# A change to a kernel

A Trainium2 kernel in Tile. Each change is traced through the code before it is run; then its result is given, and at the end why.

## The inputs

From the reference program:

~~~python
kernel_name = 'mk_gnn_resnorm_d1_gnn_r8_2b60a8'
~~~

The reference program's inputs, by name, type and shape:

~~~text
x: float32 [1250, 512]
src: int32 [40000]
dst: int32 [40000]
edge_attr_3: float32 [40000, 3]
edge_weight: float32 [40000]
L0_gnn_W1: float32 [128, 128]
L0_gnn_b1: float32 [128]
L0_gnn_W2: float32 [20, 384]
L0_gnn_b2: float32 [384]
L0_gnn_W3: float32 [128, 384]
L0_gnn_b3: float32 [384]
L0_gnn_U: float32 [128, 128]
L0_gnn_V: float32 [128, 128]
L0_gnn_Wu1: float32 [256, 128]
L0_gnn_bu1: float32 [128]
L0_gnn_Wu2: float32 [128, 384]
L0_gnn_bu2: float32 [384]
~~~

## The kernel

This version passes the check below. Parts that the changes do not touch are left out, as marked.

~~~python
import itertools
import math
from contextlib import ExitStack
import numpy as np
import concourse.bass as bass
import concourse.tile as tile
from concourse import mybir
from concourse._compat import with_exitstack
F32 = mybir.dt.float32
F16 = mybir.dt.float16
BF16 = mybir.dt.bfloat16
F32R = mybir.dt.float32r
# ... lines 13 to 16 left out
PSUM = bass.MemoryType.PSUM
P = 128
C = 128
V = 3 * C
R_CUT = 1.4415
N_RBF = 20
# ... lines 23 to 26 left out
FEAT = 32
BIAS_ROWS = 65
CARRY = 4
CHUNK = 512
TPC = CHUNK // P
CPG = 4
SHARE = 16
MARGIN = 8
WIN = SHARE + 2 * MARGIN
GSPAN = CPG * SHARE
# ... lines 37 to 39 left out
PARTS = 5
PACK = 4096.0
REC = 8
GROUP = 4
# ... lines 44 to 71 left out
):
    nc = tc.nc
    n_nodes, width = x.shape
    n_edges = src.shape[0]
    NB = -(-n_nodes // P)
    tail = n_nodes - (NB - 1) * P
    NCH = -(-n_edges // CHUNK)
    NGR = -(-NCH // CPG)
    NCP = NGR * CPG
    sh = Shared()
    sh.x, sh.src, sh.dst, sh.edge_attr, sh.edge_weight, sh.out = (
        x, src, dst, edge_attr, edge_weight, out,
    )
    sh.n_nodes, sh.width, sh.n_edges, sh.NB, sh.tail = n_nodes, width, n_edges, NB, tail
    sh.NCH, sh.NGR, sh.NCP = NCH, NGR, NCP
    const = ctx.enter_context(tc.tile_pool(name="const", bufs=1))
    fields = ctx.enter_context(tc.tile_pool(name="fields", bufs=1))
    sh.counts = fields.tile([P, NB, NGR * GSPAN + REACH - GSPAN], F16, name="counts")
    edges = sh.counts.rearrange("s a n -> s (a n)")[:NCP, : 10 * CHUNK].bitcast(F32)
    sh.att_r, sh.src_r, sh.wgt_r = (
        edges[:, a * CHUNK : (a + n) * CHUNK] for a, n in ((0, 3), (3, 1), (4, 1))
    )
    front_scope = ctx.enter_context(ExitStack())
    front = front_scope.enter_context(tc.tile_pool(name="front", bufs=1))
# ... lines 96 to 108 left out
    def numbers(shape, pattern, base, step, name):
        t = const.tile(shape, F32, name=name)
        nc.gpsimd.iota(
            t, pattern=pattern, base=base, channel_multiplier=step,
# ... lines 113 to 115 left out
    def load(engine, ap, shape, name):
        t = const.tile(shape, F32, name=name)
# ... lines 118 to 123 left out
    sh.nodes = const.tile([P, NB * width], F32, name="nodes")
    sh.xt = sh.nodes.rearrange("p (b f) -> p b f", f=width)
# ... lines 126 to 129 left out
    assert all(0 <= inside - (SHARE * c - MARGIN) < WIN for c in range(full, NCP))
# ... lines 131 to 136 left out
    size = CPG * (V + 2 * C)
    sh.more = const.tile([P, 3 * size], F32, name="more")
    sh.rooms = [
        t[:, k * size : (k + 1) * size].rearrange("p (t f) -> p t f", t=CPG)
# ... lines 141 to 147 left out
    load_all_nodes(nc.scalar, slice(V, width))
    nc.scalar.activation(warm, warm, AF.Silu)
    load_all_nodes(nc.gpsimd, slice(0, V))
    sh.w1_sb = load(nc.sync, w1, [C, C], "w1_sb")
    sh.b1_sb = load(nc.sync, b1.rearrange("(p o) -> p o", o=1), [C, 1], "b1_sb")
    first_last = slice(0, 3, 2)
    three = bias_f.rearrange("(r q) f -> r q f", q=32)[:, 0, :]
    nc.sync.dma_start(three[:, :V], b3.rearrange("(o f) -> o f", o=1).to_broadcast([3, V]))
    sh.w3_sb = load(nc.sync, w3, [C, V], "w3_sb")
    load_edges(dst_r, dst)
    for h in range(2):
        nc.sync.dma_start(
            three[:, V + h * C : V + (h + 1) * C],
            bu2.rearrange("(h o c) -> h o c", o=1, c=C)[2 * h].to_broadcast([3, C]),
# ... lines 162 to 167 left out
    sh.ones_r = const.tile([BIAS_ROWS, P], BF16, name="ones_r")
# ... lines 169 to 173 left out
    w2_sb = const.tile([P, V + CARRY], F32)
    nc.vector.memset(w2_sb, 0.0)
# ... lines 176 to 180 left out
    for i in range(GROUP):
        nc.gpsimd.dma_start(w2_sb[i * FEAT : i * FEAT + N_RBF, :V], w2)
        nc.gpsimd.dma_start(
            w2_sb[i * FEAT + N_RBF : i * FEAT + N_RBF + 1, :V], b2.rearrange("(o f) -> o f", o=1)
        )
    sh.w2_sb = w2_sb
    sh.b3, sh.bu2 = b3, bu2
    sh.number = const.tile([P, 2 * P], F16, name="number")
    nc.gpsimd.iota(
        sh.number, pattern=[[1, 2 * P]], base=0, channel_multiplier=0,
        allow_small_or_imprecise_dtypes=True,
    )
    sh.basis = const.tile([P, TPC * CPG, FEAT], F32, name="basis")
    nc.gpsimd.memset(sh.basis[:, :, N_RBF:], 0.0)
    nc.gpsimd.memset(sh.basis[:, :, N_RBF], 1.0)
    sh.node_x = const.tile([P, width], F32, name="node_x")
    nc.gpsimd.memset(sh.node_x, 0.0)
    sh.ones, sh.ident, sh.lane, sh.part, sh.half_n = ones, ident, lane, part, half_n
    sh.carried = fields.tile([P, NGR, TPC * CPG, CARRY], F32, name="carried")
    sh.attr, sh.local = sh.carried[:, :, :, :3], sh.carried[:, :, :, 3]
    sh.weight = fields.tile([P, NGR, TPC * CPG], F32, name="weight")
    sh.src_i = fields.tile([P, NGR, TPC * CPG], I32, name="src_i")
    sh.src_f = fields.tile([P, NGR, TPC * CPG], F32, name="src_f")
    sh.table1 = tc.dram_tile([NB * P, V + 2 * C], F32, name="table1")
    sh.table2 = tc.dram_tile([NB * P, width], F32, name="table2")
    def by_tile(ps, t, col, per, to, bufs=2):
# ... lines 207 to 210 left out
        nc.scalar.copy(
            to.rearrange("p g (i j) -> p i g j", i=TPC),
            tp[:, :, :NCP].rearrange("p i (g j) -> p i g j", j=CPG),
        )
    sh.by_tile = by_tile
    sh.h_t = const.tile([C, NB * P], F32, name="h_t")
    by_block = sh.h_t.rearrange("c (b p) -> c b p", p=P)
    def turn_s(blocks):
# ... lines 219 to 223 left out
        nc.scalar.copy(s_t[:, :n], tp[:, :n])
        return s_t[:, :n]
    def inner_layer(s_t, blocks):
        step = blocks[1] - blocks[0]
        hp = ps_front.tile([C, 4 * P], F32, name="pp", bufs=4)[:, : len(blocks) * P]
        nc.tensor.matmul(hp, sh.w1_sb, s_t, start=True, stop=True)
        nc.scalar.activation(
            by_block[:, blocks[0] : blocks[-1] + 1 : step, :],
            hp.rearrange("c (b p) -> c b p", p=P), AF.Silu, bias=sh.b1_sb,
        )
    sh.bias = const.tile([BIAS_ROWS, V + 2 * C], BF16, name="bias")
# ... lines 235 to 255 left out
    assert NB == 10
# ... lines 257 to 279 left out
    sh.sel = const.tile([P, 2, P], F32, name="sel")
    for k in range(2):
        nc.vector.tensor_scalar(sh.sel[:, k, :], lane, place[:, k : k + 1], None, op0=ALU.is_equal)
    nc.vector.tensor_scalar(w2_sb[:, V:], lane[:, :CARRY], own, None, op0=ALU.is_equal)
# ... lines 284 to 286 left out
    ends = front.tile([NCP, 2], F32)
    nc.vector.tensor_reduce(ends[:, 0:1], local_r, AX.X, ALU.min)
    make_rows((2,))
    inner_layer(next_s, (5, 6, 7, 8))
    nc.vector.tensor_reduce(ends[:, 1:2], local_r, AX.X, ALU.max)
    misses = front.tile([NCP, 1], F32)
    nc.vector.tensor_scalar(ends[:, 1:2], ends[:, 1:2], float(WIN - 1), None, op0=ALU.is_gt)
    nc.vector.scalar_tensor_tensor(
        misses, ends[:, 0:1], 0.0, ends[:, 1:2], op0=ALU.is_lt, op1=ALU.max
# ... lines 296 to 305 left out
    nc.vector.tensor_scalar(sh.src_r, sh.src_r.bitcast(I32), float(MARGIN), None, op0=ALU.add)
# ... lines 307 to 312 left out
    sh.u_sb = load(nc.sync, u, [C, C], "u_sb")
    sh.v_sb = load(nc.sync, v, [C, C], "v_sb")
    sh.wu1_sb = load(nc.sync, wu1.rearrange("(h p) f -> p h f", p=C), [C, 2, C], "wu1_sb")
    sh.bu1_sb = load(nc.sync, bu1.rearrange("(p o) -> p o", o=1), [C, 1], "bu1_sb")
    sh.wu2_sb = load(
        nc.sync, wu2.rearrange("p (h c) -> p h c", c=C)[:, first_last, :], [C, 2, C], "wu2_sb"
    )
# ... lines 320 to 331 left out
def load_nodes(engine, sh, to, first, end, cols, at=0):
# ... lines 333 to 342 left out
def turns(nc, rbf, r, half_n, n):
# ... lines 344 to 346 left out
    nc.vector.tensor_mul(
        turn[:, :, :N_RBF],
        ratio[:, :, None].to_broadcast([P, n, N_RBF]),
        half_n[:, None, :].to_broadcast([P, n, N_RBF]),
# ... lines 351 to 360 left out
def damp(nc, rbf, r, wave, basis, n):
# ... lines 362 to 367 left out
    nc.vector.tensor_mul(
        basis[:, :, :N_RBF],
        wave[:, :, :N_RBF],
        cut[:, :, None].to_broadcast([P, n, N_RBF]),
    )
def second_table(tc, sh):
    nc = tc.nc
    NB, width, x1, ident = sh.NB, sh.width, sh.x1, sh.ident
    with tc.tile_pool(name="upd1", bufs=1) as one, tc.tile_pool(
        name="upd2", bufs=1
    ) as two, tc.tile_pool(name="ps_upd", bufs=1, space=PSUM) as ps_upd:
        vu = one.tile([P, NB, V], F32)
        vv = one.tile([P, NB, V], F32)
        s_t, length = (
            sh.more[:, first : first + NB * P].rearrange("p (b n) -> p b n", b=NB)
            for first in (NB * width, NB * (width + P))
        )
        for b in range(NB):
# ... lines 386 to 390 left out
            nc.scalar.copy(s_t[:, b, :], tp[:, 3, :])
# ... lines 392 to 399 left out
            nc.scalar.copy(vu[:, b, :], vu_p.rearrange("p i c -> p (i c)"))
# ... lines 401 to 406 left out
            nc.scalar.copy(vv[:, b, :], vv_flat)
# ... lines 408 to 413 left out
        for b in range(NB):
# ... lines 415 to 430 left out
            row = two.tile([P, width], F32)
            nc.vector.tensor_mul(
                row[:, :V].rearrange("p (c k) -> p c k", k=3),
                vu[:, b, :].rearrange("p (c k) -> p c k", k=3),
                s13[:, 0, :, None].to_broadcast([P, C, 3]),
# ... lines 436 to 459 left out
def first_table(tc, sh):
    nc = tc.nc
    NB = sh.NB
    with tc.tile_pool(name="node1", bufs=1) as one, tc.tile_pool(
        name="node2", bufs=2
    ) as two, tc.tile_pool(name="ps_node", bufs=2, space=PSUM) as ps_node:
# ... lines 466 to 482 left out
def table_row(nc, sh, pp, b, row):
    nc.scalar.copy(row[:, V:], pp[:, C:])
    nc.vector.tensor_mul(
        row[:, :V].rearrange("p (k c) -> p k c", k=3),
        sh.xt[:, b, :V].rearrange("p (c k) -> p k c", k=3),
        pp[:, None, :C].to_broadcast([P, 3, C]),
    )
    nc.sync.dma_start(sh.table1[b * P : (b + 1) * P, :], row)
def windowed(tc, sh):
    nc = tc.nc
    NB, NGR, NCH, width = sh.NB, sh.NGR, sh.NCH, sh.width
# ... lines 494 to 496 left out
    BANK = 512
    EPG = TPC * CPG
    CASTS = 2
    FADES = 4
    assert NP == PARTS * LOW and P == 2 * GSPAN and WIN == 2 * SHARE and NGR == 2 * NB
    assert NB * width == 2 * CPG * (V + 2 * C)
    assert LOW == 2 * P and PARTS * REACH <= BANK and sh.n_nodes + MARGIN <= NP
    def lanes(g, i, j):
        c = g * CPG + j
# ... lines 506 to 509 left out
    batches = [(g, i) for g in range(NGR) for i in range(TPC) if lanes(g, i, 0)]
    NT = len(batches)
    def tiles(g, i):
        return [j for j in range(CPG) if lanes(g, i, j)]
    def runs(g, i):
        out = []
        for j in tiles(g, i):
# ... lines 517 to 520 left out
        return [(slice(js[0], js[-1] + 1), len(js), lanes(g, i, js[0])) for js in out]
    def group_rows(g):
        return max(j + 1 for j in range(CPG) if lanes(g, 0, j)) * WIN
    def last_tile(g, j):
        return max(i for i in range(TPC) if lanes(g, i, j))
    resid = tc.dram_tile([NP, width], F32, name="resid")
    spilled = tc.dram_tile([(NB + 2) * P, width], F32, name="spilled")
    counts = sh.counts
    by_group = counts.rearrange("s (p h) n -> s h p n", h=2)
    with tc.tile_pool(name="msg", bufs=4) as pool, tc.tile_pool(
        name="rbf", bufs=1
    ) as rbf, tc.manual_schedule(), ExitStack() as banks:
        number = sh.number
        turn = pool.tile([P, 2, EPG, N_RBF], F32, name="turn", bufs=1)
        upper, lower = (
            pool.tile([P, NB, width], F32R, name=name, bufs=1) for name in ("upper", "lower")
# ... lines 537 to 569 left out
        def split_sources(step):
            if step == 0:
                floors(part, LOW)
                nc.vector.scalar_tensor_tensor(
                    column, part[:, :, None].to_broadcast([P, NE, 2]), float(WIN),
                    sh.local.rearrange("p g t -> p (g t)")[:, :, None].to_broadcast([P, NE, 2]),
# ... lines 576 to 589 left out
        sums = {1: pool.tile([P, width], F32, name="sums_1", bufs=2)}
        def work():
            return ps_work.tile([P, BANK], F32, name="work")
        rows_of, msgs, onehots, turned, hots, spread = {}, {}, {}, {}, {}, {}
# ... lines 594 to 596 left out
        def gather(t, behind=None):
            g, i = batches[t]
            rows_t = next(rooms)
            for j in tiles(g, i):
                n = lanes(g, i, j)
                got = nc.gpsimd.indirect_dma_start(
# ... lines 603 to 605 left out
                    in_offset=bass.IndirectOffsetOnAxis(
                        ap=sh.src_i[:n, g, i * CPG + j : i * CPG + j + 1], axis=0
                    ),
                )
                if behind is not None and j == 0:
                    tc.add_manual_dep(
                        got.ins, behind.ins.name, sync,
                        reason="so that rows come while PE is ahead of DVE",
# ... lines 614 to 616 left out
        def make_turns(g, n, part):
            shape = [P, n, EPG, N_RBF]
            args = turn[:, :n].rearrange("p g t n -> p (g t n)")
            if part == 0:
                share = ratio[:, g * EPG : (g + n) * EPG].rearrange("p (g t) -> p g t", t=EPG)
                nc.vector.tensor_mul(
                    turn[:, :n], share[:, :, :, None].to_broadcast(shape),
                    halves[-1][:, None, None, :].to_broadcast(shape),
# ... lines 625 to 628 left out
                    whole = rbf.tile([P, N_RBF * EPG], F32, name="whole", bufs=2)
                    nc.vector.tensor_scalar(
                        whole, args[:, cols], MAGIC, MAGIC, op0=ALU.add, op1=ALU.subtract
                    )
                    nc.vector.tensor_sub(args[:, cols], args[:, cols], whole)
            elif part == 3:
                nc.scalar.activation(args, args, AF.Sin, scale=TWO_PI)
        basis = sh.basis
        halves, fading = [sh.half_n], {0: fade[:, :EPG]}
        def spare_columns(links):
            spare = links[:, PARTS * REACH :]
            assert N_RBF + FADES * EPG <= BANK - PARTS * REACH
            nc.scalar.copy(spare[:, :N_RBF], sh.half_n)
            halves.append(spare[:, :N_RBF])
            return spare[:, N_RBF : N_RBF + FADES * EPG]
        def bring_fades(g):
            n = min(FADES, NGR - g) * EPG
            nc.scalar.copy(fades_at[:, :n], fade[:, g * EPG : g * EPG + n])
            for k in range(0, n, EPG):
                fading[g + k // EPG] = fades_at[:, k : k + EPG]
        def make_basis(g):
            nc.vector.tensor_mul(
                basis[:, :, :N_RBF],
                turn[:, (g + 1) % 2 if g else 0],
                fading.pop(g)[:, :, None].to_broadcast([P, EPG, N_RBF]),
            )
        def carry(g):
            nc.scalar.copy(basis[:, :, N_RBF + 1 : N_RBF + 1 + CARRY], sh.carried[:, g])
        def turn_basis(g):
            tp = work()
            for i in range(TPC):
                nc.tensor.transpose(
                    tp[:, i * P : (i + 1) * P],
                    basis[:, i * CPG : (i + 1) * CPG, :].rearrange("p t f -> p (t f)"), ident,
                )
            turned[g] = pool.tile([P, TPC, P], F32, name="basis_t", bufs=2)
            nc.scalar.copy(turned[g].rearrange("p i e -> p (i e)"), tp)
        def clear_rest(t, tile, engine=nc.vector):
            g, i = batches[t]
            for j in tiles(g, i):
                m = lanes(g, i, j)
                if m < P:
                    engine.memset(tile[m:, j], 0.0)
        def make_hot(t):
            hots[t] = pool.tile([P, CPG, WIN], F32, name="hot", bufs=2)
            spread[t] = pool.tile([P, CPG, 3, WIN], F32, name="spread", bufs=2)
            clear_rest(t, hots[t])
            clear_rest(t, spread[t])
            for js, n, m in runs(*batches[t]):
                shape = [m, n, WIN]
# ... lines 679 to 685 stand in the diff
            for js, n, m in runs(*batches[t]):
                shape = [m, n, 3, WIN]
# ... lines 688 to 694 stand in the diff
            onehots[t] = pool.tile([P, CPG, P], F16, name="one", bufs=3)
            for j in tiles(g, i):
                e = g * EPG + i * CPG + j
                nc.scalar.activation(
                    onehots[t][:, j, :], number[:, :P], AF.Abs, bias=low[:, e : e + 1]
                )
        def mark_sources(t):
            g, i = batches[t]
            for j in tiles(g, i):
                e = g * EPG + i * CPG + j
                one = onehots[t][:, j, :]
# ... lines 706 to 717 stand in the diff
        def messages(t):
            g, i = batches[t]
# ... lines 720 to 732 stand in the diff
        def make_pair(t):
            g, i = batches[t]
            pair = pool.tile([P, CPG, PARTS * WIN], F16, name="pair", bufs=2)
            for js, n, m in runs(g, i):
                e = g * EPG + i * CPG + js.start
                shape = [m, n, PARTS * WIN // 2, 2]
                nc.vector.tensor_tensor(
                    pair[:m, js, :].rearrange("p t (l h) -> p t l h", h=2),
                    number[:m, : PARTS * WIN].rearrange("p (l h) -> p l h", h=2)[
                        :, None
                    ].to_broadcast(shape),
                    column[:m, e : e + n, None, :].to_broadcast(shape),
                    op=ALU.is_equal,
                )
            pairs[t] = pair
        def add_messages(t):
            g, i = batches[t]
            if i == 0:
                aggs[g] = ps_sum.tile([P, width], F32, name="agg")
            agg, msg, js = aggs[g], msgs.pop(t), tiles(g, i)
            for j in js:
                nc.tensor.matmul(
                    agg[j * WIN : (j + 1) * WIN, :], hots[t][:, j, :],
                    msg[:, j, :width], start=(i == 0), stop=False, skip_group_check=True,
                )
            for c in range(3):
                for j in js:
                    nc.tensor.matmul(
                        agg[j * WIN : (j + 1) * WIN, c * C : (c + 1) * C],
                        spread[t][:, j, c, :], msg[:, j, width:],
                        start=False, stop=(i == last_tile(g, j) and c == 2),
                        skip_group_check=True,
                    )
        def count_links(t):
            g, i = batches[t]
            if i == 0:
                adjs[g] = all_links
            adj, one, pair, js = adjs[g], onehots.pop(t), pairs.pop(t), tiles(g, i)
            to = adj[:, : PARTS * REACH].rearrange("s (p n) -> s p n", n=REACH)
            if i == 0 and g:
                nc.tensor.matmul(
                    to[:, :, : REACH - GSPAN], ident, passed.pop(g),
                    start=True, stop=False, skip_group_check=True,
                )
            for j in js:
                m = lanes(g, i, j)
                at = j * SHARE
                nc.tensor.matmul(
                    to[:, :, at : at + WIN], one[:m, j, :],
                    pair[:m, j, :].rearrange("e (p n) -> e p n", n=WIN),
                    start=(i == 0 and j == js[0] and g == 0), stop=(i == last_tile(g, j)),
                    skip_group_check=True,
                )
        def close_group(g):
            agg, rows = aggs.pop(g), group_rows(g)
            if g % 2 == 0:
                assert rows == P
                sums[g] = pool.tile([P, width], F32, name="sums_0", bufs=1)
                nc.scalar.copy(sums[g], agg)
            else:
                if rows < KEPT:
                    assert rows == P - WIN
                    nc.vector.memset(sums[g][rows:KEPT, :], 0.0)
                own = min(rows, KEPT)
                nc.scalar.copy(sums[g][:own, :], agg[:own, :])
            adj = links(g)
            if g + 1 < NGR:
                passed[g + 1] = pool.tile([P, PARTS, REACH - GSPAN], F32, name="passed", bufs=1)
                nc.scalar.copy(passed[g + 1], adj[:, :, GSPAN:])
            high = pool.tile([P, PARTS, GSPAN], F32, name="high", bufs=1)
            nc.scalar.activation(
                high, adj[:, :, :GSPAN], AF.Identity, scale=1.0 / PACK, bias=magic[:, 0:1]
            )
            nc.scalar.activation(kept(g, 1), high, AF.Identity, bias=magic[:, 1:2])
            if g % 2 and g + 2 < NGR:
                assert rows == P
                sums[g + 2] = pool.tile([P, width], F32, name="sums_1", bufs=2)
                nc.scalar.copy(sums[g + 2][P - WIN :, :], agg[P - WIN :, :])
# ... lines 811 to 818 left out
        def reach(g):
            return tiles(g, 0)[-1] * SHARE + WIN
# ... lines 821 to 824 left out
        def sum_block(b, k):
            if k == 0:
                blks[b] = (
                    work() if b < NB - 1 else ps_sum.tile([P, BANK], F32, name="begun")
# ... lines 829 to 833 left out
        def fetch_nodes(b):
            rows = sh.n_nodes + MARGIN - b * P
            nc.gpsimd.memset(node_x[rows // 32 * 32 :, :], 0.0)
            load_nodes(nc.sync, sh, node_x[:, None, :], b, b + 1, slice(0, width), b)
        QUARTER = P // 4
# ... lines 839 to 846 left out
        def after_factors(got):
            tc.add_manual_dep(
                got.ins, made.ins.name, sync, reason="so that transfers spread over the batches"
            )
        def keep_part(b, k):
            rows = slice(k * QUARTER, (k + 1) * QUARTER)
            after_factors(nc.sync.dma_start(
                resid[b * P + rows.start : b * P + rows.stop, :], sh.h_t[rows, :width]
            ))
        def take_block(b):
            blk, xb = blks.pop(b), node_x
            x1 = pool.tile([P, width], F32, name="x1", bufs=2)
# ... lines 859 to 865 left out
        def keep_rest(b):
            both = sh.h_t[:, :width]
# ... lines 868 to 874 left out
        def turn_nodes(b):
            tp = work() if b < NB - 1 else ps_sum.tile([P, width], F32, name="agg")
# ... lines 877 to 881 left out
            nc.scalar.copy(x_t.rearrange("p i n -> p (i n)"), tp)
            upd[b] = [x_t]
        def times_u(b):
            x_t = upd[b][0]
            vu_p = work() if b < NB - 1 else ps_sum.tile([P, BANK], F32, name="adj")
# ... lines 887 to 893 left out
        def keep_vu(b):
            vu = pool.tile([P, V], F32, name="vu", bufs=1)
            nc.scalar.copy(vu, upd[b][1])
            upd[b][1] = vu
        def times_uv(b):
            x_t = upd[b][0]
            vv_p = work() if b < NB - 1 else ps_sum.tile([P, BANK], F32, name="begun")
# ... lines 901 to 907 left out
            if b < NB - 1:
                vv = pool.tile([P, V], F32, name="vv", bufs=1)
                nc.scalar.copy(vv, vv_p[:, :V])
# ... lines 911 to 955 left out
        def factors(b):
            vu, vv, h_t = upd[b]
            sp = work()
            if b == NB - 1:
                nc.tensor.matmul(sp[:, : 2 * C], sh.ones_r, sh.bias[:, V:], start=True, stop=False)
                nc.tensor.matmul(
                    sp[:, : 2 * C], h_t, sh.wu2_sb.rearrange("p h c -> p (h c)"),
                    start=False, stop=True,
                )
                upd[b] = [vu, vv, sp[:, C : 2 * C], sp[:, :C]]
                return
            layer(sp[:, :C], h_t, 0, True)
            s1 = pool.tile([P, C], F32, name="s1", bufs=1)
            nc.scalar.copy(s1, sp[:, :C])
            upd[b].append(s1)
        def scale_row(b):
            vu, vv, h_t, s1 = upd[b]
            row = x1s[b][:, :V]
            nc.vector.tensor_mul(
                row.rearrange("p (c k) -> p c k", k=3),
                vu.rearrange("p (c k) -> p c k", k=3),
                s1[:, :, None].to_broadcast([P, C, 3]),
            )
        def dot_row(b):
            vu, vv, h_t, s1 = upd[b]
            prod = pool.tile([P, V], F32, name="square", bufs=1)
            nc.vector.tensor_mul(prod, x1s[b][:, :V], vv)
            upd[b] = [h_t, prod]
        def end_row(b):
            h_t, prod = upd.pop(b)
            s = x1s[b][:, V:]
            if b == NB - 1:
                for to in upper[:, b, V:], s:
                    nc.vector.tensor_add(to, prod, h_t)
                part_row(b, 1)
                ended.append(
                    nc.vector.tensor_sub(lower[:, b, V:], s, upper[:, b, V:].bitcast(F32))
                )
                return
            sp = work()
            if b in by_vector:
                layer(sp[:, :C], h_t, 1, True)
                nc.vector.tensor_add(s, prod, sp[:, :C])
                return
            layer(sp[:, :C], h_t, 1, False)
            over_parts(sp[:, :C], prod, False)
            nc.scalar.copy(x1s[b][:, V:], sp[:, :C])
        def part_row(b, k):
            cols = slice(0, width if b < NB - 1 else V)
            to = upper[:, b, cols]
            if k == 0:
                nc.scalar.copy(to, x1s[b][:, cols])
            else:
                nc.vector.tensor_sub(lower[:, b, cols], x1s[b][:, cols], to.bitcast(F32))
        accs, rest, ended = {}, {}, []
        ACCS = 1 + 2 + CPG
        def accumulator(b):
            if b == ACCS + 1:
                return work()
            if b in (0, ACCS):
# ... lines 1016 to 1024 stand in the diff
        def rows_from(ap, first, n):
            return ap[first * P : (first + n) * P, :].rearrange("(n p) f -> p n f", p=P)
        def load_begun(first):
            n = min(5, len(chains) - first)
            to = five_rows()
            nc.sync.dma_start(to[:, :n, :], rows_from(spilled, first, n))
            for k in range(n):
                partial.setdefault(row_order[first + k][0], []).append(to[:, k, :])
        def load_rest(first):
            n = min(5, NB - 1 - first)
            to = five_rows()
            nc.sync.dma_start(to[:, :n, :], rows_from(resid, first, n))
            for k in range(n):
                b = first + k
                rest[b] = to[:, k, :]
        def add_begun(bs):
            for b in bs:
                for part in partial.pop(b):
                    behind_rows(nc.gpsimd.tensor_add(rest[b], rest[b], part))
        def behind_rows(made):
            if ended:
                tc.add_manual_dep(
                    made.ins, ended[0].ins.name, sync,
                    reason="so that DVE ends the last rows with no other engine at its ports",
                )
        casts = {}
        def cast_counts(copy, name, bufs, size, blocks):
            to = pool.tile([P, size, P], F32R, name=name, bufs=bufs)
            n = 0
            for begin, end, b, wide in blocks:
                m = (end - begin) * wide
                view = counts[:, begin:end, b * P : (b + wide) * P]
                if wide > 1:
                    assert end == begin + 1
                    view = view.rearrange("s a (b n) -> s (a b) n", n=P)
                cast = copy(to[:, n : n + m, :], view)
                behind_rows(cast)
                for k in range(m):
                    casts[(begin, b + k) if wide > 1 else (begin + k, b)] = to[:, n + k, :]
                n += m
        def products(acc, b, first, end, start, stop):
            for a in range(first, end):
                for k, rows in enumerate((upper, lower)):
                    nc.tensor.matmul(
                        acc, casts[a, b], rows[:, a, :],
                        start=(start and a == first and k == 0),
                        stop=(stop and a == end - 1 and k == 1),
                    )
        begun, partial = {}, {}
        def begin_out(chain, a):
            b, begin, end = chain
            if a == begin:
                accs[b] = ps_sum.tile([P, BANK], F32, name="begun")
            products(accs[b], b, a, a + 1, a == begin, a == end - 1)
            if a == end - 1:
                to = pool.tile([P, width], F32, name="begun", bufs=1)
                nc.scalar.copy(to, accs.pop(b))
                n = row_order.index(chain)
# ... lines 1083 to 1118 left out
        last_step = {}
        for t, (g, _) in enumerate(batches):
            last_step[g] = t
        first, early, late, dve, mid = {}, {}, {}, {}, {}
        def at(when, step, rank, fn, *args):
            when.setdefault(step, []).append((rank, fn, args))
        for g in range(NGR):
            end = last_step[g] + 1
            at(early, end, 0, close_group, g)
            at(dve, end, 5, low_counts, g)
        for t in range(NT):
            if t + 1 < NT:
                at(first, t, 9, distances, t + 1)
                at(early, t, 5, mark_sources, t + 1)
        for g in range(1, NGR, 2):
# ... lines 1134 to 1139 left out
            at(early, base + 2, 7, carry, g)
            at(first, base + 3, 1, turn_basis, g)
            if n > 1:
                at(dve, base + 3, 4, make_basis, g + 1)
                at(early, base + 3, 7, carry, g + 1)
                at(early, base + 5, 1, turn_basis, g + 1)
        begins, ends = [], {}
        for b in range(NB):
            begin = last_step[2 * b + 1] + 1
            begins.append(begin)
            if b < NB - 1:
                assert begin == 8 * b + 8
                at(late, begin, 1, sum_block, b, 0)
                at(first, begin + 1, 1, sum_block, b, 1)
                links_at = (
                    (dve, 1, 1, take_block), (dve, 2, 6, keep_rest), (early, 3, 6, turn_nodes),
                    (early, 4, 1, times_u), (late, 4, 1, times_uv), (late, 5, 1, lengths),
                    (first, 6, 3, root), (late, 6, 1, hidden), (first, 7, 1, curve),
                    (late, 7, 1, factors), (dve, 8, 1, scale_row),
                    (dve, 9 if begin + 10 < NT else 8, 3, dot_row),
                )
                last = (early, 10, 6)
            else:
                at(late, begin - 2, 9, sum_block, b, 0)
                at(late, begin, 1, sum_block, b, 1)
                links_at = (
                    (dve, 0, 3, take_block), (dve, 1, 2, keep_rest), (early, 1, 6, turn_nodes),
                    (early, 2, 1, times_uv), (late, 2, 1, times_u), (late, 3, 1, lengths),
                    (first, 4, 3, root), (early, 4, 1, hidden), (first, 5, 1, curve),
                    (early, 5, 1, factors), (dve, 6, 1, scale_row),
                    (dve, 6, 1, dot_row),
                )
                last = (first, 7, 1)
            if b in by_vector:
                for step in (4, 8) if b < NB - 1 else (2, 6):
                    if b < NB - 1 and step == 4:
                        at(first, begin + step + 1, 0, add_parts, b)
                    else:
                        at(dve, begin + step, 4, add_parts, b)
            if b < NB - 1:
                for k in range(4):
                    at(mid, begin - 5 + k, 1, fetch_part, b, k)
            else:
                at(dve, begin - 3, 9, fetch_nodes, b)
            if b < NB - 2:
                for k in range(4):
                    at(mid, begin + 7 + k // 2, 2, keep_part, b, k)
            for when, step, rank, fn in links_at:
                at(when, begin + step, rank, fn, b)
            when, step, rank = last
            if begin + step < NT:
                ends[b] = end = begin + step
                at(when, end, rank, end_row, b)
                parts = (first, end + 1, 2), (dve, end + 1, 6)
            else:
                ends[b] = end = begin + min(step, 9)
                at(first, end, 1, end_row, b)
                parts = ((dve, end, 9),) * 2 if b < NB - 1 else ((dve, end - 1, 2),)
            if b == NB - 3:
                parts = parts[0], (dve, NT - 1, 9)
            if b == NB - 2:
                parts = parts[0], (dve, begins[b] + 10, 5)
# ... lines 1202 to 1222 stand in the diff
            if a == chain[1]:
                block = (a, chain[2], chain[0], 1)
                at(dve, step - 1, 9, cast_counts, nc.scalar.copy, "cast", CASTS, NB - 1, [block])
            at(when, step, 8, begin_out, chain, a)
            after = step + 1 if a == chain[2] - 1 else step
        at(early, NT, 1, ready_root)
        at(dve, NT - 4, 2, load_rest, 0)
# ... lines 1230 to 1241 stand in the diff
            (early, 0, 1), (late, 0, 2), (early, 1, 1), (late, 2, 1), (late, 3, 1),
            (late, 4, 2), (early, 5, 3), (late, 5, 7),
        )
        left = iter(units)
        for when, step, n in spare:
            for b, a in itertools.islice(left, n):
                at(when, NT + step, 7, add_out, b, a, a + 1)
        assert next(left, None) is None
        copy = nc.gpsimd.tensor_copy
        at(
            dve, NT + 2, 8, cast_counts, copy, "cast_last", 1, NB + 2,
# ... lines 1253 to 1263 stand in the diff
                fn(*args)
        att_r, wgt_r = sh.att_r, sh.wgt_r
        def turn_u():
            tp = work()
            nc.tensor.transpose(tp[:, :C], sh.u_sb, ident)
            ut = pool.tile([C, P], F32, name="n_t", bufs=1)
            nc.scalar.copy(ut, tp[:, :C])
            upd["ut"] = ut
        def make_uv():
            tp = work()
            nc.tensor.matmul(tp[:, :C], upd.pop("ut"), sh.v_sb, start=True, stop=True)
            nc.scalar.copy(uv_sb, tp[:, :C])
        at(late, 1, 1, turn_u)
        at(late, 2, 1, make_uv)
        def turn_weights():
            sh.by_tile(ps_rows, wgt_r, 0, 1, sh.weight)
        def turn_attr(k):
            sh.by_tile(ps_rows, att_r, k, 3, sh.attr[:, :, :, k])
        uv_sb = pool.tile([C, C], F32, name="uv", bufs=1)
        with tc.tile_pool(name="ps_rows", bufs=1, space=PSUM) as ps_rows:
            turn_weights()
            ratios()
            cosines()
            for k in range(4):
                make_turns(0, 1, k)
            for k in range(3):
                turn_attr(k)
            fades(0)
            fades(1)
            make_basis(0)
            carry(0)
            split_sources(0)
            split_sources(1)
            nc.vector.memset(sums[1][P - WIN :, :], 0.0)
        ps_work = banks.enter_context(tc.tile_pool(name="ps_work", bufs=1, space=PSUM))
        ps_sum = banks.enter_context(tc.tile_pool(name="ps_sum", bufs=1, space=PSUM))
        eb = ps_work.tile([P, CPG, BANK], F32, name="eb")
        all_links = ps_sum.tile([P, BANK], F32, name="adj")
        fades_at = spare_columns(all_links)
        turn_basis(0)
        bring_fades(1)
        for g in range(1 + FADES, NGR, FADES):
            at(early, 4 * g - 3, 6, bring_fades, g)
        distances(0)
        mark_sources(0)
        ahead = 4
        for t in range(min(ahead, NT)):
            gather(t)
        edge_factors(0)
        for t in range(max(*first, *early, *late, *dve, *mid) + 1):
            if t < NT:
                messages(t)
            run(first, t)
            if 1 <= t <= NT:
# ... lines 1318 to 1325 stand in the diff
            run(late, t)
            run(dve, t)
        assert NB == ACCS + 3
        soon_out = 0, 3, 4
        for k, rows in enumerate((upper, lower)):
            for b in soon_out:
# ... lines 1332 to 1340 stand in the diff
                store_out(order[k - 2], nc.sync)
            if k == NB - 1:
                norm_out(order[k - 1])
            end_out(order[k])
            for b in out_behind.get(order[k], ()):
                add_out(b, first_out.get(b, 0), NB)
        store_out(order[-2], nc.scalar)
        norm_out(order[-1], nc.vector)
        store_out(order[-1], nc.scalar)
def general(tc, sh):
    with ExitStack() as ctx:
        _general(ctx, tc, sh)
def _general(ctx, tc, sh):
    nc = tc.nc
    n_edges, width, NB = sh.n_edges, sh.width, sh.NB
    lane, ident = sh.lane, sh.ident
    nc.vector.memset(sh.xt[:, NB - 1, :], 0.0)
    nc.scalar.dma_start(
        sh.xt[:, : NB - 1, :], sh.x[: (NB - 1) * P, :].rearrange("(b p) f -> p b f", p=P)
    )
    nc.scalar.dma_start(sh.xt[: sh.tail, NB - 1, :], sh.x[(NB - 1) * P :, :])
    first_table(tc, sh)
    EP = max(p for p in range(1, P + 1) if n_edges % p == 0)
    EJ = n_edges // EP
    NG = n_edges // (GROUP * P) + NB
    NT = NG * GROUP
    edges = ctx.enter_context(tc.tile_pool(name="edges", bufs=1))
    sh.bu2_sb = edges.tile([P, 2, C], F32, name="bu2_sb")
    for h, first in ((0, 0), (1, 2 * C)):
        part_of = bass.AP(tensor=sh.bu2.tensor, offset=sh.bu2.offset + first, ap=[[0, P], [1, C]])
        nc.sync.dma_start(sh.bu2_sb[:, h, :], part_of)
    x1 = sh.x1 = sh.xt
    xt = sh.more[:, : NB * width].rearrange("p (b f) -> p b f", f=width)
    nc.vector.memset(xt[:, NB - 1, :], 0.0)
    nc.scalar.dma_start(
        xt[:, : NB - 1, :], sh.x[: (NB - 1) * P, :].rearrange("(b p) f -> p b f", p=P)
    )
    nc.scalar.dma_start(xt[: sh.tail, NB - 1, :], sh.x[(NB - 1) * P :, :])
    sort_scope = ctx.enter_context(ExitStack())
    sort_pool = sort_scope.enter_context(tc.tile_pool(name="sort", bufs=1))
    dst_i = sort_pool.tile([EP, EJ], I32)
    nc.sync.dma_start(dst_i, sh.dst.rearrange("(p j) -> p j", p=EP))
    src_e = sort_pool.tile([EP, EJ], I32)
    nc.sync.dma_start(src_e, sh.src.rearrange("(p j) -> p j", p=EP))
    attr_e = sort_pool.tile([EP, EJ, 3], F32)
    nc.sync.dma_start(attr_e, sh.edge_attr.rearrange("(p j) k -> p j k", p=EP))
    assert EJ <= sh.NGR * TPC * CPG
    weight_e = sh.weight.rearrange("p g t -> p (g t)")[:EP, :EJ]
    nc.sync.dma_start(weight_e, sh.edge_weight.rearrange("(p j) -> p j", p=EP))
    before = edges.tile([P, P], F32)
    diff = sort_pool.tile([P, P], I32)
    nc.gpsimd.iota(diff, pattern=[[1, P]], base=0, channel_multiplier=-1)
    nc.vector.tensor_scalar(before, diff, 0.0, None, op0=ALU.is_gt)
# ... lines 1394 to 1401 left out
    records = tc.dram_tile([P * NT, REC], F32, name="records")
    sums1 = tc.dram_tile([NG * P, width], F32, name="sums1")
    sums2 = tc.dram_tile([NG * P, width], F32, name="sums2")
    slots = edges.tile([P, NT, REC], F32)
    nc.gpsimd.memset(slots, 0.0)
    nc.gpsimd.memset(slots[:, :, 3], 1.0)
    nc.gpsimd.memset(slots[:, :, 4], -1.0)
    nc.sync.dma_start(records.rearrange("(p t) f -> p t f", t=NT), slots)
# ... lines 1410 to 1419 left out
    assert EJ <= width
# ... lines 1421 to 1431 left out
    first = sort_pool.tile([EP, NB], F32)
    with tc.tile_pool(name="ps_sort", bufs=1, space=PSUM) as ps_sort:
# ... lines 1434 to 1455 left out
    slot = sort_pool.tile([EP, EJ], F32)
# ... lines 1457 to 1464 left out
    nc.vector.scalar_tensor_tensor(row_i, lane_i, float(NT), tile_i, op0=ALU.mult, op1=ALU.add)
# ... lines 1466 to 1485 left out
    nc.vector.tensor_scalar(last_i, last_f, sh.part, None, op0=ALU.add)
    sort_scope.close()
    got = nc.sync.dma_start(slots, records.rearrange("(p t) f -> p t f", t=NT))
    sync = mybir.DependencyInfo(mybir.DependencyClass.Sync, mybir.DependencyReason.DATA)
    for st in scatters:
        tc.add_manual_dep(got.ins, st.ins.name, sync, reason="it reads all edges' records")
    src_i = edges.tile([P, NT], I32)
    nc.vector.tensor_copy(src_i, slots[:, :, 5])
    basis = edges.tile([P, NT, FEAT], F32)
# ... lines 1495 to 1497 left out
    TQ = NT // NQ
    with tc.tile_pool(name="rbf", bufs=2) as rbf:
        for q in range(NQ):
            ts = slice(q * TQ, (q + 1) * TQ)
            wave = waves(nc, rbf, turns(nc, rbf, slots[:, ts, 3], sh.half_n, TQ), TQ)
            damp(nc, rbf, slots[:, ts, 3], wave, basis[:, ts, :], TQ)
    def edge_sums(table, sums, begin, finish, add, pool, ps_agg):
        wide = table.shape[1]
        hots, aggs = {}, {}
        running = [zeros]
        def close_group(g):
            total_g = pool.tile([P, width], F32, name="total_g", bufs=4)
# ... lines 1510 to 1514 left out
        for step in range(NT + LAG):
            t = step
            if t < NT:
# ... lines 1518 to 1526 left out
                nc.vector.tensor_scalar(hots[t], lane, slots[:, t, 4:5], None, op0=ALU.is_equal)
            t = step - LAG
            if t >= 0:
                g, i = divmod(t, GROUP)
                if i == 0:
                    aggs[g] = ps_agg.tile([P, width], F32, name="agg")
# ... lines 1533 to 1538 left out
        for b in range(NB):
            block = pool.tile([P, width], F32, name="block", bufs=4)
# ... lines 1541 to 1547 left out
    with tc.tile_pool(name="msg", bufs=4) as pool, tc.tile_pool(
        name="ps_agg", bufs=2, space=PSUM
    ) as ps_agg, tc.tile_pool(name="ps_eb", bufs=4, space=PSUM) as ps_eb, tc.tile_pool(
        name="ps_bt", bufs=2, space=PSUM
    ) as ps_bt, tc.manual_schedule():
        basis_t, ebs, msgs = {}, {}, {}
        def turn_basis(g):
# ... lines 1555 to 1559 left out
            nc.scalar.copy(basis_t[g], tp)
        def edge_factors(t):
            g, i = divmod(t, GROUP)
            if i == 0 and g + 1 < NG:
                turn_basis(g + 1)
            ebs[t] = ps_eb.tile([P, V], F32, name="eb")
            rows = slice(i * FEAT, i * FEAT + N_RBF + 1)
            nc.tensor.matmul(
                ebs[t], basis_t[g][rows, :], sh.w2_sb[rows, :V], start=True, stop=True
            )
        def begin1(t, rows_t):
            if t + LEAD < NT:
                edge_factors(t + LEAD)
            eb = ebs.pop(t)
            msg = pool.tile([P, V + 2 * C], F32, name="msg")
            nc.vector.tensor_mul(msg[:, V:], rows_t[:, V:], eb[:, C:])
            along = pool.tile([P, V], F32, name="along")
            for k in range(3):
                nc.scalar.activation(
                    along[:, k * C : (k + 1) * C], msg[:, V + C :], AF.Copy,
                    scale=slots[:, t, k : k + 1],
                )
            nc.vector.tensor_mul(
                by_component(msg[:, :V]),
                by_component(rows_t[:, :V]),
                eb[:, None, :C].to_broadcast([P, 3, C]),
            )
            msgs[t] = msg, along
        def finish1(t):
            msg, along = msgs.pop(t)
            nc.vector.tensor_add(msg[:, :V], msg[:, :V], along)
            return msg[:, : V + C]
# ... lines 1592 to 1599 left out
        for t in range(LEAD):
            edge_factors(t)
        edge_sums(sh.table1, sums1, begin1, finish1, add1, pool, ps_agg)
    second_table(tc, sh)
    with tc.tile_pool(name="fin", bufs=3) as pool, tc.tile_pool(
        name="ps_fin", bufs=2, space=PSUM
    ) as ps_agg:
        nc.vector.tensor_add(xt, xt, x1)
        def add2(b, block):
            nc.vector.tensor_add(x1[:, b, :], xt[:, b, :], block)
            n = P if b < NB - 1 else sh.tail
            y = pool.tile([P, width], F32, name="y")
# ... lines 1612 to 1621 left out
def kernel(**inputs):
# ... lines 1623 to 1626 left out
    for name in _INS:
        a = np.ascontiguousarray(inputs[name])
        arrays[f"in_{name}_dram"] = a
        args.append(
            nc.dram_tensor(
                f"in_{name}_dram", a.shape, mybir.dt.from_np(a.dtype), kind="ExternalInput"
            ).ap()
        )
    for i, (shape, dtype) in enumerate(_OUTS):
        args.append(
            nc.dram_tensor(
                f"out_{i}_dram", shape, mybir.dt.from_np(np.dtype(dtype)), kind="ExternalOutput"
# ... lines 1639 to 1644 left out
~~~

## The check

Each version is built for the chip and then run in the instruction-level simulator with its race detector on. The run must end, and the outputs must be finite and agree with the reference within bounds. A version can fail by a data race, a semaphore race, a deadlock, NaN or inf, wrong values, a read of memory that it has not written, or a refusal by the build. The simulator fills memory that was never written with NaN and refuses most reads of bytes that still belong to an earlier tile. Tile gives a tile its slot at its first write; tiles of one tag take their slots in the order in which the code first writes them, while other ready work may be reordered; a deadlock over slots is found when the kernel is built.

## Change 1, to the kernel above

~~~diff
--- before.py
+++ after.py
@@ -679,7 +679,7 @@
                 nc.vector.tensor_tensor(
                     hots[t][:m, js, :],
                     lane[:m, None, :WIN].to_broadcast(shape),
-                    eb[:m, js, V + 3 : V + 4].to_broadcast(shape),
+                    factors_of(t, js)[:m, :, V + 3 : V + 4].to_broadcast(shape),
                     op=ALU.is_equal,
                 )
         def make_spread(t):
@@ -688,7 +688,7 @@
                 nc.vector.tensor_mul(
                     spread[t][:m, js],
                     hots[t][:m, js, None, :].to_broadcast(shape),
-                    eb[:m, js, V : V + 3, None].to_broadcast(shape),
+                    factors_of(t, js)[:m, :, V : V + 3, None].to_broadcast(shape),
                 )
         def distances(t):
             g, i = batches[t]
@@ -706,12 +706,16 @@
                 nc.scalar.activation(
                     one, one, AF.Relu, scale=less[:, e : e + 1], bias=worth[:, e : e + 1]
                 )
+        def bank(t):
+            return CPG // 2 if t == NT - 2 else 0
+        def factors_of(t, js):
+            return eb[:, js.start + bank(t) : js.stop + bank(t)]
         def edge_factors(t):
             g, i = batches[t]
             for j in tiles(g, i):
                 rows = slice(j * FEAT, j * FEAT + N_RBF + 1 + CARRY)
                 made = nc.tensor.matmul(
-                    eb[:, j, : V + CARRY], turned[g][rows, i, :], sh.w2_sb[rows, :],
+                    eb[:, bank(t) + j, : V + CARRY], turned[g][rows, i, :], sh.w2_sb[rows, :],
                     start=True, stop=True,
                 )
             return made
@@ -720,13 +724,13 @@
             msg = rows_of.pop(t)
             make_hot(t)
             for js, n, m in runs(g, i):
-                nc.vector.tensor_mul(msg[:m, js, V:], msg[:m, js, V:], eb[:m, js, C:V])
+                nc.vector.tensor_mul(msg[:m, js, V:], msg[:m, js, V:], factors_of(t, js)[:m, :, C:V])
             make_spread(t)
             for js, n, m in runs(g, i):
                 nc.vector.tensor_mul(
                     msg[:m, js, :V].rearrange("p t (k c) -> p t k c", k=3),
                     msg[:m, js, :V].rearrange("p t (k c) -> p t k c", k=3),
-                    eb[:m, js, None, :C].to_broadcast([m, n, 3, C]),
+                    factors_of(t, js)[:m, :, None, :C].to_broadcast([m, n, 3, C]),
                 )
             make_pair(t)
             msgs[t] = msg
@@ -1016,9 +1020,9 @@
                 return ps_sum.tile([P, width], F32, name="agg")
             if b in (1, ACCS + 2):
                 return ps_sum.tile([P, BANK], F32, name="adj")
-            if b == 2:
+            if b == CPG + 2:
                 return ps_sum.tile([P, BANK], F32, name="begun")
-            return eb[:, b - 3, :]
+            return eb[:, b - 2, :]
         def five_rows():
             to = next(rooms)
             return to.rearrange("p h f -> p (h f)").rearrange("p (n f) -> p n f", f=width)
@@ -1202,21 +1206,21 @@
             for k, (when, step, rank) in enumerate(parts):
                 at(when, step, rank, part_row, b, k)
         chains = (
-            (0, 0, 3), (1, 0, 3), (2, 0, 3), (3, 0, 4), (4, 0, 4), (5, 0, 5),
-            (0, 3, 5), (1, 3, 5), (6, 0, 6), (2, 3, 6), (7, 0, 7), (3, 4, 7),
+            (0, 0, 2), (0, 2, 3), (3, 0, 4), (1, 0, 4), (5, 0, 5), (2, 0, 5),
+            (4, 0, 6), (6, 0, 6), (0, 3, 7), (7, 0, 7), (8, 0, 6), (1, 4, 7),
         )
         row_order = sorted(chains)
         for b, _, end in row_order:
             begun[b] = end
         units = [(chain, a) for chain in chains for a in range(*chain[1:])]
         slots = (
-            (0, early), (1, late), (2, late), (3, late), (4, early),
+            (0, early), (0, late), (1, late), (2, late), (3, early), (3, late), (4, early),
             (4, late), (5, late), (6, late), (7, early), (7, late),
         )
         after = 0
-        free_slots = [(8 * c + step, when) for c in range(4, NB) for step, when in slots]
+        free_slots = [(8 * c + step, when) for c in range(3, NB) for step, when in slots]
         for chain, a in units:
-            ready = max(ends[a] + 2, last_step[2 * chain[0] + 1] + 4, after)
+            ready = max(ends[a] + 2, last_step[2 * chain[0] + 1] + 3, after)
             while free_slots[0][0] < ready:
                 free_slots.pop(0)
             step, when = free_slots.pop(0)
@@ -1230,12 +1234,12 @@
         for step, first_row in zip((NT - 2, NT - 1, NT + 1), range(0, len(chains), 5), strict=True):
             at(dve, step, 8, load_begun, first_row)
         at(dve, NT, 8, load_rest, 5)
-        for step, bs in ((NT, (0, 1)), (NT + 1, (3, 2))):
+        for step, bs in ((NT, (0, 3)), (NT + 1, (4, 1, 6))):
             at(dve, step, 10, add_begun, bs)
-        at(first, ends[NB - 1], 8, add_begun, (4, 5, 6))
-        at(first, ends[NB - 1], 10, add_begun, (7,))
+        at(first, ends[NB - 1], 8, add_begun, (5, 2, 7))
+        at(first, ends[NB - 1], 10, add_begun, (8,))
         old = NB - 1
-        soonest = (4, 5, 6, 3, 0)
+        soonest = (2, 3, 4, 5, 0)
         units = [(b, a) for b in soonest for a in range(begun[b], old - 1)]
         units += [(b, old - 1) for b in soonest]
         spare = (
@@ -1253,11 +1257,11 @@
             [(old, NB, 0, NB), (begun[ACCS], old, ACCS, 1)],
         )
         for when, step, rank, bs in (
-            (dve, NT - 2, 9, (4, 5)), (dve, NT - 2, 9, (6, 3, 0)), (first, ends[NB - 1], 0, (1, 2)),
+            (dve, NT - 2, 9, (2, 3)), (dve, NT - 2, 9, (4, 5, 0)), (first, ends[NB - 1], 0, (1, 6)),
             (first, ends[NB - 1], 9, (old,)), (first, ends[NB - 1], 11, (ACCS + 1,)),
         ):
             blocks = [(begun.get(b, 0), old, b, 1) for b in bs]
-            by = nc.scalar.copy if bs == (1, 2) else copy
+            by = nc.scalar.copy if bs == (1, 6) else copy
             at(when, step, rank, cast_counts, by, "cast", CASTS, NB - 1, blocks)
         def run(when, step):
             for _, fn, args in sorted(when.get(step, []), key=lambda task: task[0]):
@@ -1318,8 +1322,11 @@
                 add_messages(t - 1)
                 count_links(t - 1)
             run(early, t)
-            if t + 1 < NT:
+            if t + 1 < NT - 2:
                 made = edge_factors(t + 1)
+            if t + 1 in (NT - 3, NT - 2):
+                assert all(len(tiles(*batches[u])) == CPG // 2 for u in range(NT - 3, NT))
+                edge_factors(t + 2)
             if t + ahead < NT:
                 gather(t + ahead, made if t + ahead < NT - 2 else None)
             run(mid, t)
@@ -1332,9 +1339,9 @@
                 nc.tensor.matmul(
                     accs[b], casts[old, b], rows[:, old, :], start=False, stop=(k == 1)
                 )
-        order = (0, 3, 4, 1, 2, 5, 6, ACCS, old, ACCS + 1)
-        first_out = {1: begun[1], 2: begun[2], 5: old, 6: old, ACCS: begun[ACCS]}
-        out_behind = {0: (1, 2), 4: (5, 6, ACCS), 1: (old, ACCS + 1)}
+        order = (0, 3, 4, 1, 6, 5, 2, ACCS, old, ACCS + 1)
+        first_out = {b: begun[b] for b in (1, 6, ACCS, ACCS + 1)} | {2: old, 5: old}
+        out_behind = {0: (1, 6), 4: (5, 2, ACCS), 1: (old, ACCS + 1)}
         for k in range(NB):
             if k > 1:
                 norm_out(order[k - 2])
~~~

### Trace

1. The diff, in order.
- `make_hot` and `make_spread` read `eb` through `factors_of(t, js)`.
- `bank(t)` is 2 for t = NT-2, else 0. `edge_factors` writes `eb[:, bank(t) + j]`, and `messages` reads the same bank.
- `accumulator`: PSUM tag "begun" goes to b = 6; `eb[:, b - 2]` goes to b = 2..5.
- `chains`, `slots`, `free_slots` (from c = 3) and `ready` (+3 in place of +4) are new. These place `begin_out`, which uses PSUM tag "begun", the "cast" tiles and DRAM `spilled`.
- The `add_begun` sets, `soonest` and the cast sets change.
- The main loop issues edge factors two steps ahead near the end.
- `order`, `first_out` and `out_behind` change.

2. Sizes. NB = 10 and NGR = 20. `assert begin == 8 * b + 8` for b < 9 makes groups 0..17 four batches each. The new assertion wants two tiles in each of the last three batches, while `assert rows == P - WIN` points to three tiles at i = 0 of group 19. Both hold for 79 chunks whose last reaches only i = 0. So NT = 80, and batches 77, 78, 79 have two tiles.

3. Does the early factor write hit live banks? At t = 76, `edge_factors(77)` writes banks 0,1 and `edge_factors(78)` writes banks 2,3. `messages(76)`, which reads banks 0..2, was issued at the top of step 76. At t = 77, `edge_factors(79)` writes banks 0,1 after `messages(77)` read them. Batch 78 reads banks 2,3 through `bank(78) = 2`. Each batch is written once, before its reader: `if t + 1 < NT - 2` ends at batch 77. The slice `js.start + 2 : js.stop + 2` stays within 4 banks. VectorE still has a single PSUM tensor input in these multiplies. This part is sound.

4. `made` after step 76 is no longer renewed. `gather(t + ahead, ...)` stops at t = 75, so the dependency on `made` there is current; `keep_part` only needs some earlier instruction. No trouble.

5. Unit counts. `begun` from the sorted chains is 0:7, 1:7, 2:5, 3:4, 4:6, 5:5, 6:6, 7:7, 8:6. `soonest` gives 3+4+2+3+1 = 13 units, plus 5 = 18. `spare` takes 1+2+1+1+1+2+3+7 = 18, so `next(left, None) is None` holds.
Cast sizes: (2,3) gives 4+5 = 9, (4,5,0) gives 3+4+2 = 9, (1,6) gives 2+3 = 5, (9) gives 9, (8) gives 3; all fit `NB - 1` = 9. "cast_last" is 10+2 = 12 = `NB + 2`. Twelve chains fit the 12 row blocks of `spilled`, and the strict zip has three entries.

6. When do chain units run? `ends[a]` = 8a + 18 for a ≤ 7, so `ready` = max(8a + 20, 8b + 10, after). Each c gives the steps 0e, 0l, 1, 2, 3e, 3l, 4e, 4l, 5, 6, 7e, 7l. By hand:
- (0,0,2): 24e, 28e. (0,2,3): 36e. (3,0,4): 37, 38, 39e, 44e.
- (1,0,4): 45, 46, 47e, 47l. (5,0,5): 50, 51e, 51l, 52e, 52l.
- (2,0,5): 53, 54, 55e, 55l, 56e. (4,0,6): 57, 58, 59e, 59l, 60e, 60l.
- (6,0,6): 61, 62, 63e, 63l, 64e, 64l. (0,3,7): 65, 66, 67e, 68e.
- (7,0,7): 69, 70, 71e, 71l, 72e, 72l, 73.
- (8,0,6): 74, 75e, 75l, 76e, 76l, 77, so `after` = 78.
- (1,4,7): 78 late, 79 early, 79 late.

Cross-check: from 37 to 79 there are 4 + 60 = 64 slots; 50 units are placed and 14 slots are skipped. The list ends exactly on the last slot.

7. The same calculation on the passing code (c from 4, ten steps, 8b + 11) ends (7,0,7) at 71l and (3,4,7) at 72e, 73, 74. There, every chain was over four steps before 78.

8. What else uses tag "begun" in `ps_sum` around 78? The pool has `bufs=1`, and PSUM is full: `work` 1, `eb` 4, `adj`, `agg` and `begun` one each, 8 banks. For b = 9, `blks[b] = ( work() if b < NB - 1 else ps_sum.tile([P, BANK], F32, name="begun")`. It is scheduled by `at(late, begin - 2, 9, sum_block, b, 0)` with begin = 80, so at step 78 late, rank 9. `begin_out` for unit (1,4,7), a = 4, is at 78 late with rank 8, before it.

9. Orders on TensorE under `manual_schedule()`:
- 78 late, rank 8: `products(accs[1], ...)`, first write of a "begun" tile.
- 78 late, rank 9: `sum_block(9, 0)`, a second "begun" tile. Its body is partly left out; since sums reach PSUM by matmul, and the work is split into k = 0 and k = 1, its k = 0 write is taken to be a matmul.
- 79 early and 79 late: a = 5 and a = 6 into the first tile, and only then `nc.scalar.copy(to, accs.pop(b))`.

Can the second tile get its slot? It needs the first tile released, which depends on the matmuls of step 79 and on the ScalarE copy after them. Those matmuls stand behind the `sum_block` matmul on the same engine, and the Trainium skill states that MATMULs start and complete in program order. The wait therefore closes on itself: a slot cycle. No second buffer breaks it.

10. A second consequence of the late chain: the sorted `row_order` puts (1,4,7) at index 4. `load_begun(0)` runs at `NT - 2` = 78 in `dve` and reads `rows_from(spilled, 0, 5)`, including index 4, whose store follows the unit at 79 late. In trace order the load comes first, so no dependency on that store arises and the row block is unwritten. `add_begun` adds that row into `rest[1]`, so block 1 would rest on unwritten rows. This would show only in a running kernel.

11. Remaining places. `five_rows` at 76, 78, 79, 80, 81 takes the rooms of batches 75..79; each was last read by `add_messages` at least one step before. The add sets (0,3), (4,1,6), (5,2,7), (8) cover all nine blocks once, after their row loads were issued. `eb` banks 0..3 as accumulators first open at step 80, after `messages(79)`. `begun` for b = 6 opens in the closing loop, after block 9 is done with that bank. These hold.

12. Weighing. The factor banks are consistent, but the chain timetable now runs to 79 and collides with the step-78 use of the single "begun" bank. The slot cycle is found when the kernel is built, ahead of the unwritten row of step 10. The remaining doubt is the unprinted body of `sum_block`: if k = 0 wrote nothing, the unwritten row would be the failure instead. The forecast is a deadlock over the PSUM slot "begun".

Verdict before the run: it deadlocks (chance of passing: 5 in 100).

### Result

The version deadlocked.

~~~text
DeadlockException: Deadlock detected!
Tile cast_5760 (needed by I-5761, InstTensorCopy from kernel.py::1064) is waiting for a slot of tag 'cast' (without tag= or offset=, a tile's tag is its name) of pool 'msg' (bufs=2); all of that tag's slots are held by cast_5721, cast_5757.
Tile begun_5754 (needed by I-5755, InstMatmult from kernel.py::834) is waiting for a slot of tag 'begun' (without tag= or offset=, a tile's tag is its name) of pool 'ps_sum' (bufs=1); all of that tag's slots are held by begun_5751.
If the tiles on a line above must be live at the same time, raise bufs= for their tag or give some of them another tag.
  line 1648, in kernel: with tile.TileContext(nc) as tc:
~~~

## Trying a fix

Step 9 found it: begun_5754, for the matmul at line 834, is block 9's tile; begun_5751 is chain (1,4,7)'s. The cast line is likely a consequence: cast_5721 belongs to that unfinished chain. Two earlier slots and a chain swap must end all chains before step 78.

~~~diff
--- before.py
+++ after.py
@@ -1208,5 +1208,5 @@
         chains = (
             (0, 0, 2), (0, 2, 3), (3, 0, 4), (1, 0, 4), (5, 0, 5), (2, 0, 5),
-            (4, 0, 6), (6, 0, 6), (0, 3, 7), (7, 0, 7), (8, 0, 6), (1, 4, 7),
+            (4, 0, 6), (6, 0, 6), (0, 3, 7), (7, 0, 7), (1, 4, 7), (8, 0, 6),
         )
         row_order = sorted(chains)
@@ -1215,6 +1215,6 @@
         units = [(chain, a) for chain in chains for a in range(*chain[1:])]
         slots = (
-            (0, early), (0, late), (1, late), (2, late), (3, early), (3, late), (4, early),
-            (4, late), (5, late), (6, late), (7, early), (7, late),
+            (0, early), (0, late), (1, late), (2, early), (2, late), (3, early), (3, late), (4, early),
+            (4, late), (5, early), (5, late), (6, late), (7, early), (7, late),
         )
         after = 0
~~~

By recount (7,0,7) ends at 72 late, (1,4,7) takes 73 late, 74 early and 74 late, and (8,0,6) runs from 75 early to 77 late. Tag "begun" is then free before step 78, and row 4 is stored before load_begun(0). The readiness bounds, chain set, row indices and cast sizes stay. The risk is a fault later in the closing order that the deadlock hid; the recount found none, so passing is likely. Chance of passing: 83 in 100.

The patched version passed the check.

The pass confirms that the deadlock is gone and that no second fault fails this check; the patched version was not run on a chip. The patch cures the fault and keeps every chain, giving up only the order of the last two. The first try's "must end all chains before step 78" is too strict: a chain that ends at 78 late, rank 8, still precedes rank 9. By recount the two slots alone, without the swap, would end the last chain there; that was not tested. That `spilled` row 4 is stored in time rests on left-out lines.

## Why change 1 failed

A tag with one buffer deadlocks where a use of one tile, or anything that this use waits for, is queued on an in-order engine behind the next tile's first write. Here the last use is a ScalarE copy, and the matmuls that it waits for are the ones queued behind that write on TensorE. The message gives the single buffer (`bufs=1`); the printed ranks give the order under `manual_schedule()`. Before the change the last chain ended at step 74, so its copy was issued four steps ahead of `sum_block(9, 0)`.

On a chip. The build stops while the instructions are being ordered, so no program exists and nothing reaches a chip.

On a chip. The build stops while the instructions are being ordered, so no program exists and nothing reaches a chip.

The trace in hindsight. The forecast was right, by the true cause. Steps 6, 8 and 9 decided it, and a recount gives the same slots. One detail of step 11 is false: `add_messages(75)` is issued in step 76 itself, so the room of batch 75, which `load_rest(0)` takes at dve 76 by the trace's own mapping, was last read earlier in that same step and not at least one step before. It has no bearing on the result.

Step 9 guessed that `sum_block` with k = 0 writes by matmul, since its body is left out; I-5755, an InstMatmult, settles that. Which room `five_rows` takes rests on left-out lines.

Step 10, the row at index 4 loaded before its store, was never reached in the failing version, and the store itself is unprinted. In the patched version that chain ends at 74 late, so the pass does not test the hazard. The trace did not foresee the "cast" wait.

To carry over. When a change reorders accumulation chains packed into free steps, compute the open and close steps of every chain and compare them with every other opening of the same one-buffer tag, rank by rank within a step.
